# A change to a kernel

A Trainium2 kernel in raw Bass. Each change is traced through the code before it is run; then its result is given, and at the end why.

## The inputs

From the reference program:

~~~python
kernel_name = 'mk_seq_preln_d1_jaxref_r2_58f5d5'
~~~

The reference program's inputs, by name, type and shape:

~~~text
L0_attn_hidden_states: float32 [4, 1024, 1024]
L0_attn_Wq: float32 [1024, 1024]
L0_attn_bq: float32 [1024]
L0_attn_Wk: float32 [1024, 1024]
L0_attn_bk: float32 [1024]
L0_attn_Wv: float32 [1024, 1024]
L0_attn_bv: float32 [1024]
L0_ffn_weight: float32 [1024, 1024]
L0_ffn_scale_weight: float32 [1024]
L0_ffn_bias: float32 [1024]
~~~

## The kernel

This version passes the check below. Parts that the changes do not touch are left out, as marked.

~~~python
from contextlib import ExitStack
import concourse.bass as bass
from concourse import mybir
F32 = mybir.dt.float32
F32R = mybir.dt.float32r
U32 = mybir.dt.uint32
ALU = mybir.AluOpType
ACT = mybir.ActivationFunctionType
AX = mybir.AxisListType
P = 128
BATCH, SEQ, HID, HEADS = 4, 1024, 1024, 16
HD = HID // HEADS
PAIRS = HEADS // 2
KC = HID // P
TILES = SEQ // P
HALF = 512
BLK = 128
STEPS = SEQ // (2 * BLK)
TOPK = 64
EPS = 1e-5
SLICES = 3 * PAIRS
BUFS = SLICES // 2
EVENTS = STEPS + 1
MISC = 4
ROUNDS = BATCH + 1
NEWTON = 3
ROOT_GUESS = 0x5F3759DF
GUESS_LINKS = 5
LN_LINKS = GUESS_LINKS + 3 * NEWTON
SKIP = float(1 << 20)
# ... lines 31 to 36 stand in the diff
HALF_PAIRS = PAIRS // 2
def build(nc, rows_in, cols_in, wstream, bq, bk, bv, scale_ffn, bias_ffn, out):
    q_rows = nc.dram_tensor("q_rows", (SEQ * HEADS, HD), F32, kind="Internal").ap()
    ctx_rows = nc.dram_tensor("ctx_rows", (ROWS, HD), F32, kind="Internal").ap()
    stat_rows = nc.dram_tensor("stat_rows", (BATCH, 2, SEQ), F32, kind="Internal").ap()
    idx_dram = nc.dram_tensor("idx_dram", (BATCH, 2 * HEADS * TOPK), U32, kind="Internal").ap()
    q_tiles = q_rows.rearrange("(t p h) d -> p t (h d)", p=P, h=HEADS)
    ctx_tiles = ctx_rows.rearrange("(t p h) d -> p t (h d)", p=P, h=HEADS)
    out_tiles = out.rearrange("n (t p) c -> (n t) p c", p=P)
    with ExitStack() as ctx:
# ... lines 47 to 49 left out
        def sem(name):
            return ctx.enter_context(nc.semaphore(name))
        xT_hi, xT_lo = sb("xT_hi", [P, KC, SEQ], F32R), sb("xT_lo", [P, KC, SEQ], F32R)
        q_store = sb("q_store", [P, PAIRS, SEQ])
        w_raw = [sb(f"w_raw{b}", [P, KC * P]) for b in range(2)]
        w_hi = [sb(f"w_hi{b}", [P, KC * P], F32R) for b in range(2)]
        w_lo = [sb(f"w_lo{b}", [P, KC * P], F32R) for b in range(2)]
        qT_cur = sb("qT_cur", [P, SEQ])
        q_nat = sb("q_nat", [P, TILES, P])
# ... lines 59 to 65 left out
        x_buf, x_norm = sb("x_buf", [P, 2, HID]), sb("x_norm", [P, 2, HID])
        ident = sb("ident", [P, P])
        bq_c, bk_c, bv_c = sb("bq_c", [P, PAIRS]), sb("bk_c", [P, PAIRS]), sb("bv_c", [P, PAIRS])
        bias_b = sb("bias_b", [P, HID])
# ... lines 70 to 89 left out
        neg_max = sb("neg_max", [P, 4 * EVENTS])
        row_sum, row_inv = sb("row_sum", [P, 4 * EVENTS]), sb("row_inv", [P, 4 * EVENTS])
# ... lines 92 to 94 left out
        g_sum = sb("g_sum", [P, HD])
        g_ctx = sb("g_ctx", [P, PAIRS, HD])
# ... lines 97 to 102 stand in the diff
        pv = ctx.enter_context(nc.psum_tensor("pv", [P, 512], F32))
        misc = ctx.enter_context(nc.psum_tensor("misc", [P, 512], F32))
        score4 = score[:, :].rearrange("p (g k) -> p g k", g=4)
        const_in = sem("const_in"); bias_in = sem("bias_in"); ident_zero = sem("ident_zero"); ident_set = sem("ident_set")
# ... lines 107 to 109 left out
        w_split = [sem(f"w_split{b}") for b in range(2)]
# ... lines 111 to 116 left out
        xT_hi_set = sem("xT_hi_set"); xT_set = sem("xT_set")
        lin_in = [sem(f"lin_in{b}") for b in range(2)]
        ln_set = sem("ln_set"); lin_turned = sem("lin_turned"); lin_hi_set = sem("lin_hi_set"); lin_set = sem("lin_set")
        proj_done = [sem(f"proj_done{h}") for h in range(2)]
        proj_free = [sem(f"proj_free{h}") for h in range(2)]
# ... lines 122 to 125 left out
        q_stored = [sem(f"q_stored{h}") for h in range(2)]
# ... lines 127 to 132 left out
        p_turned = sem("p_turned"); pT_hi_set = sem("pT_hi_set"); pT_set = sem("pT_set")
# ... lines 134 to 138 left out
        ctx_set = sem("ctx_set")
        ctx_stored = [sem(f"ctx_stored{b}") for b in range(2)]
# ... lines 141 to 146 stand in the diff
            return lo, hi, lo - (i * BLK - BLK // 2)
        def groups(s):
# ... lines 149 to 152 left out
            return [(None, 0, 256)]
        def tile_tokens(j):
# ... lines 155 to 160 stand in the diff
        HI_AT = {(6, 4): (0, 1, 2, 3), (6, 5): (4, 5, 6, 7), (7, 0): (0, 1, 2, 3), (7, 1): (4, 5, 6, 7)}
        def column(k):
            return x_buf[:, 1, :] if k == KC - 1 else q_store[:, k, :]
        X_COUNT = 2 * TILES
        score_banks = [score[:, h * 512:h * 512 + 512] for h in range(2)]
        proj_banks, turn_banks = [proj[:, h, :] for h in range(2)], [turn[:, h * 512:h * 512 + 512] for h in range(2)]
# ... lines 167 to 171 left out
        def _(sp):
            for b in range(2):
                sp.sem_inc(q_stored[b], 16)
                sp.sem_inc(o_stored[b], 16)
# ... lines 176 to 204 left out
            def load_last_column(n, following):
                if following:
                    sp.wait_ge(rows_seen, n * TILES + TILES)
                    apart(sp)
                sp.dma_start(x_buf[:, 1, :], cols_in[n * KC + 2 * KC - 1]).then_inc(last_col_in, 16)
# ... lines 210 to 215 left out
            def spread_stats(n):
# ... lines 217 to 220 left out
                for i, dst in enumerate((mean_b, rstd_b)):
                    sp.dma_start(dst, stat_rows[n, i].partition_broadcast(P)).then_inc(stat_in, 16)
# ... lines 223 to 228 stand in the diff
                    sp.dma_start(w_raw[0][:, :], next_slices[0]).then_inc(raw_in[0], 16)
                if hp == HALF_PAIRS:
                    if following:
# ... lines 232 to 237 stand in the diff
                    sp.wait_ge(w_split[1], n * BUFS + PAIRS // 2 + 3 + hp)
                    sp.dma_start(w_raw[1][:, :], next_slices[1]).then_inc(raw_in[1], 16)
                store_ctx(n, hp, 2)
                if hp == HALF_PAIRS - 1 and following:
                    save_stats(n)
                store_ctx(n, hp, 3)
            def batch(n, following):
                sp.wait_ge(xT_set, n * X_COUNT + X_COUNT)
# ... lines 246 to 248 left out
                for i in range(PAIRS):
                    for h in range(2):
# ... lines 251 to 253 left out
                        sp.dma_start(q_tiles[:, 4 * h:4 * h + 4, i * P:i * P + P],
                                     q_nat[:, 4 * h:4 * h + 4, :]).then_inc(q_stored[h], 16)
# ... lines 256 to 258 left out
                for hp in range(PAIRS):
# ... lines 260 to 268 left out
                    if hp == 2:
                        load_last_column(n, following)
            for i in range(2):
                load_slice(0, i)
            sp.dma_start(bias_b[:, :], bias_ffn.partition_broadcast(P)).then_inc(bias_in, 16)
            for i in range(2, 4):
                load_slice(0, i)
            with sp.Fori(0, BATCH - 1) as n:
# ... lines 277 to 301 stand in the diff
                pool.sem_inc(w_split[b], 1)
                pool.sem_inc(ctx_stored[b], 16)
            pool.sem_inc(ctx_set, STEPS)
            pool.memset(ident[:, :], 0.0).then_inc(ident_zero, 1)
            pool.wait_ge(ident_zero, 1)
            pool.affine_select(out=ident[:, :], in_=ident[:, :], compare_op=ALU.not_equal, fill=1.0, base=0,
# ... lines 308 to 311 left out
            def split(n, i, b, count, bank=None, done=None):
                pool.wait_ge(raw_in[b], 16 * count + 16)
                if bank is not None:
                    pool.wait_ge(proj_done[bank], done)
                apart(pool)
                pool.tensor_copy(w_hi[b][:, :], w_raw[b][:, :]).then_inc(w_hi_set, 1)
# ... lines 318 to 330 left out
            def normalise(n, hp, s):
                u = n * PAIRS + hp
                pool.wait_ge(inv_set, u * EVENTS + s + 1)
                pool.wait_ge(pv_free, u * EVENTS + s + 2)
                pool.wait_ge(ctx_stored[s % 2], u * (16 * STEPS // 2) + 16 * (s // 2) + 16)
                pool.tensor_tensor(ctx_out[:, s % 2].rearrange("p b h d -> p h b d"),
                                   pv_sum[:, s % 2].rearrange("p (h b) d -> p h b d", h=2),
                                   row_inv[:, 4 * s:4 * s + 4].rearrange("p (h b) -> p h b", h=2).unsqueeze(3)
                                   .broadcast_to([P, 2, 2, HD]),
                                   ALU.mult).then_inc(ctx_set, 1)
# ... lines 341 to 354 left out
            def gather(n, half):
                pool.wait_ge(idx_cols_in, n * 128 + 64 * half + 64)
                if half == 0:
                    for h in range(2):
                        pool.wait_ge(q_stored[h], n * (16 * PAIRS) + 16 * PAIRS + 16)
# ... lines 360 to 364 left out
            def unit(n, hp, key=True, value=True, second_half=False):
# ... lines 366 to 372 left out
                for s in range(STEPS - 1):
                    normalise(n, hp, s)
# ... lines 375 to 380 stand in the diff
                store_rows(n, 0)
                split_even(n, PAIRS + 2)
# ... lines 383 to 385 left out
                with pool.Fori(0, HALF_PAIRS) as hp:
                    unit(n, hp)
# ... lines 388 to 393 stand in the diff
                for b in range(2):
                    pool.wait_ge(ctx_stored[b], (n + 1) * (16 * PAIRS * STEPS // 2) + 16)
                pool.wait_ge(g_set, n * PAIRS + PAIRS)
                apart(pool)
                for hp in range(PAIRS):
                    pool.indirect_dma_start(ctx_rows, bass.IndirectOffsetOnAxis(ap=idx_cols[:, 1, hp:hp + 1], axis=0),
                                            g_ctx[:, hp, :], None, bounds_check=ROWS - 1, oob_is_err=False
                                            ).then_inc(scattered, 16)
                pool.wait_ge(scattered, (n + 1) * (16 * PAIRS))
            for b in range(2):
                split(0, b, b, 0)
            split_even(0, 2)
            split_by_half(0, 3)
# ... lines 407 to 419 stand in the diff
        @block.tensor
        def _(pe):
            pe.wait_ge(ident_set, 1)
            pe.wait_ge(edge_zero, 1)
            def project(b, half, bank, part):
                terms = [(w, x, k) for w, x in ((w_hi, xT_hi), (w_lo, xT_hi), (w_hi, xT_lo)) for k in range(KC)]
                for m in range(12 * part, 12 * part + 12):
                    w, x, k = terms[m]
                    mm = pe.matmul(proj[:, bank, :], w[b][:, k * P:k * P + P], x[:, k, half * HALF:half * HALF + HALF],
                                   start=(m == 0), stop=(m == 23), skip_group_check=True)
                return mm
            def project_half(n, i, half, parts=(0, 1)):
                b = i % 2
                for part in parts:
# ... lines 434 to 437 left out
                    mm = project(b, half, half, part)
                    if part == 1:
                        mm.then_inc(proj_done[half], 1)
            def project_pair(first, count, b, half, part):
                if part == 0:
                    if half == 0:
                        pe.wait_ge(w_split[b], count + 2)
                    pe.wait_ge(proj_free[b], first + half + 1)
                mm = project(b, half, b, part)
                if part == 1:
                    mm.then_inc(proj_done[b], 1)
            def turn_first(t):
                src, bank = q_store[:, t, :], (score_banks, turn_banks)[t % 2]
                pe.wait_ge(xn_set, t + 1)
                for h in range(2):
                    if t >= 2:
                        pe.wait_ge(xT_set, 2 * (t - 2) + h + 1)
                    for k in range(KC // 2):
                        c = h * HALF + k * P
                        mm = pe.transpose(bank[h][:, k * P:k * P + P], src[:, c:c + P], ident[:, :])
# ... lines 458 to 464 left out
            def turn_norms(n, half):
# ... lines 466 to 468 left out
                for t in range(TILES):
                    mm = pe.transpose(score[0:HALF_HEADS, t * P:t * P + P], norms[:, t, heads], ident[:, :])
# ... lines 471 to 498 left out
            def scores(u, s, first):
# ... lines 500 to 503 left out
                for qs, ks, first, stop in ((qT_hi, kT_hi, True, False), (qT_lo, kT_hi, False, False),
                                            (qT_hi, kT_lo, False, True)):
                    for b in range(2):
                        i = 2 * s + b
                        lo, hi, col = window(i)
                        for h in range(2):
                            r = slice(h * HD, h * HD + HD)
                            at = h * 512 + b * 256 + col
                            mm = pe.matmul(score[:, at:at + hi - lo], qs[r, i * BLK:i * BLK + BLK], ks[r, lo:hi],
                                           start=(first and b == 0), stop=stop, skip_group_check=True)
                mm.then_inc(scored, 1)
            def turn_p(u, s):
                for h in range(2):
# ... lines 517 to 519 left out
                    for b in range(2):
                        for c in range(2):
# ... lines 522 to 525 left out
                            mm = pe.transpose(turn[0:rows, col:col + P], probs[:, src:src + rows], ident[:, :])
                    mm.then_inc(p_turned, 1)
            def weigh(u, s):
                pe.wait_ge(pv_free, u * EVENTS + s + 1)
                for h in range(2):
                    pe.wait_ge(pT_set, 2 * (u * EVENTS + s) + h + 1)
                    for b in range(2):
                        g = h * 2 + b
                        for m, (pt, c) in enumerate(((pT_hi, 0), (pT_hi, 1), (pT_lo, 0), (pT_lo, 1))):
                            mm = pe.matmul(pv[:, g * P:g * P + P], pt[:, (g * 2 + c) * P:(g * 2 + c) * P + P],
                                           v_nat[:, 2 * s + b + c, h, :], start=(m == 0), stop=(m == 3))
                mm.then_inc(pv_done, 1)
            def turn_v(u, g, first):
# ... lines 539 to 543 left out
                for j, col in V_GROUPS[g]:
                    a, z = tile_tokens(j)
                    mm = pe.transpose(misc[0:z - a, col:col + P], vT[:, a:z], ident[:, :])
# ... lines 547 to 551 left out
            def global_scores(u):
                pe.wait_ge(m_set, u * MISC + 4)
                for qs, ks, first, stop in ((gq_hi, kT_hi, True, False), (gq_lo, kT_hi, False, False),
                                            (gq_hi, kT_lo, False, True)):
                    for h in range(2):
                        mm = pe.matmul(score[:, h * 512:h * 512 + 512], qs[:, :], ks[:, h * 512:h * 512 + 512],
                                       start=first, stop=stop, skip_group_check=True)
                mm.then_inc(scored, 1)
            def turn_gp(u):
                pe.wait_ge(exp_set, 2 * (u * EVENTS + EVENTS))
                apart(pe)
                for j in range(TILES + 1):
                    a, z = tile_tokens(j)
                    dst = turn[0:z - a, (j - 1) * P:j * P] if 0 < j else misc[0:64, 0:P]
                    mm = pe.transpose(dst, probs[:, a:z], ident[:, :])
                mm.then_inc(p_turned, 2)
            def global_weigh(u):
                pe.wait_ge(pT_set, 2 * (u * EVENTS + EVENTS))
                pe.wait_ge(pv_free, u * EVENTS + EVENTS)
                for m, pt in enumerate((pT_hi, pT_lo)):
                    for j in range(TILES + 1):
                        col = ((j - 1) % (TILES + 1)) * P
# ... lines 574 to 595 stand in the diff
                scores(u, 2, first)
                part(2)
                weigh(u, 1)
                turn_p(u, 2)
                scores(u, 3, first)
                part(3)
# ... lines 602 to 604 left out
                part(4)
                global_scores(u)
                weigh(u, 3)
# ... lines 608 to 613 stand in the diff
                if part == 0 and b == 0:
                    pe.wait_ge(xT_set, (half + 1) * (X_COUNT // 2))
                project_pair(0, 0, b, half, part)
# ... lines 617 to 647 left out
            for b in range(2):
                for part in range(2):
                    opening_q(b, 1, part)
            head(0)
            with pe.Fori(0, BATCH - 1) as n:
# ... lines 653 to 686 stand in the diff
                act.sem_inc(proj_free[h], 1)
            act.wait_ge(ident_set, 1)
            act.copy(probs[:, 0:1], ident[:, 0:1])
            turn8 = turn[:, :].rearrange("p (k t) -> p k t", k=KC)
# ... lines 691 to 696 left out
            def column_hi(n, i, half):
                k, tok = COLS[i], slice(half * HALF, half * HALF + HALF)
                act.wait_ge(col_scaled, n * KC + i + 1)
                if i == 0:
                    act.wait_ge(proj_done[1], n * SLICES + SLICES - 1 + half)
# ... lines 702 to 757 left out
            def exps(u, s):
                for h in range(2):
                    act.wait_ge(max_set, 2 * (u * EVENTS + s) + h + 1)
                    for b in range(2):
                        lo, hi, col = window(2 * s + b)
# ... lines 763 to 771 left out
            def p_hi_out(u, s):
                for h in range(2):
                    act.wait_ge(p_turned, 2 * (u * EVENTS + s) + h + 1)
                    act.copy(pT_hi[:, h * 512:h * 512 + 512], turn[:, h * 512:h * 512 + 512]).then_inc(pT_hi_set, 1)
            def gp_hi_out(u):
                act.wait_ge(p_turned, 2 * (u * EVENTS + EVENTS))
                act.copy(pT_hi[:, 0:1024], turn[:, :])
                act.copy(pT_hi[:, 1024:1152], misc[:, 0:P]).then_inc(pT_hi_set, 2)
            pv4 = pv[:, :].rearrange("p (g d) -> p g d", g=4)
            def pv_lo_out(u, s):
                act.wait_ge(pv_done, u * EVENTS + s + 1)
                act.copy(pv_lo[:, :, :], pv4[:, :, HD:P]).then_inc(pv_lo_set, 1)
            def g_lo_out(u):
# ... lines 785 to 790 stand in the diff
                    if last:
                        if following:
                            early_q_out(n + 1, b, h)
                    elif b == 0:
                        v_out(n, hp + 1, h)
                    else:
                        k_hi_out(n, hp + 1, h)
                def columns(place):
# ... lines 799 to 807 stand in the diff
                out(0, 0)
# ... lines 809 to 823 left out
                if not last:
                    act.wait_ge(scored, u * EVENTS + EVENTS)
# ... lines 826 to 829 left out
                out(0, 1)
# ... lines 831 to 836 stand in the diff
                    for h in range(2):
# ... lines 838 to 866 left out
            act.wait_ge(sums_set, TILES - FIRST)
# ... lines 868 to 877 left out
                    early_q_out(0, hp, h)
# ... lines 879 to 899 stand in the diff
            dve.sem_inc(o_set, 2)
# ... lines 901 to 906 left out
            dve.memset(v_nat[HD:P, 0:TILES + 1:TILES, :, :].bitcast(F32), 0.0).then_inc(edge_zero, 1)
# ... lines 908 to 913 left out
            turn8 = turn[:, :].rearrange("p (k t) -> p k t", k=KC)
# ... lines 915 to 922 left out
            def moments(src, i, last=True, seen=None):
                for half in range(2):
                    stats = dve.bn_stats(ln_stats[:, i, half, :], src[:, half * 512:half * 512 + 512])
                if seen is not None:
                    stats.then_inc(seen, 1)
                elif last:
                    stats.then_inc(ln_step, 1)
            def roots(steps, size=1, at=0, between=None, stages=(0, 1), given=None):
                links = [1 if 0 in stages else GUESS_LINKS]
                link = link_of(steps, links, between)
                var, minus_half, bits, rstd, sq, less = (x[:, at:at + size] for x in (ln_var, ln_minus_half, ln_bits, ln_rstd,
                                                                                      ln_sq, ln_less))
                if 0 in stages:
                    dve.wait_ge(ln_step, steps + 1)
                    apart(dve)
                    if given is not None:
                        last = given()
                    else:
                        for i in range(at, at + size):
                            last = dve.bn_aggr(ln_mv[:, i, :], ln_stats[:, i, :, :].rearrange("p a b -> p (a b)"))
                    link(last)
                    dve.tensor_scalar(minus_half, ln_mv[:, at:at + size, 1], EPS, -0.5, ALU.add, ALU.mult)
                    link(dve.tensor_scalar(var, ln_mv[:, at:at + size, 1], EPS, None, ALU.add))
                    link(dve.tensor_scalar(bits, var.bitcast(U32), 1, None, ALU.logical_shift_right))
                    link(dve.tensor_scalar(rstd.bitcast(U32), bits, -1.0, float(ROOT_GUESS), ALU.mult, ALU.add))
                    assert links[0] == GUESS_LINKS
                if 1 in stages:
                    for _ in range(NEWTON):
                        link(dve.tensor_tensor(sq, rstd, rstd, ALU.mult))
                        link(dve.tensor_tensor(less, sq, minus_half, ALU.mult))
                        link(dve.scalar_tensor_tensor(rstd, less, 1.5, rstd, ALU.add, ALU.mult))
                    assert links[0] == LN_LINKS
            def normalise(src, dst, i, done):
                dve.tensor_scalar(dst, src, ln_mv[:, i, 0:1], ln_rstd[:, i:i + 1], ALU.subtract, ALU.mult).then_inc(done, 1)
            FIRST_STEPS = 2 * LN_LINKS
            ROW_STEPS = (BATCH - 1) * LN_LINKS
# ... lines 959 to 1055 left out
            def v_lo_out(u, g):
                dve.wait_ge(m_hi_set, u * MISC + g + 1)
                for rows, j, step, count, col in V_PIECES[g]:
                    tiles = slice(j, j + step * (count - 1) + 1, step)
                    last = dve.tensor_tensor(v_nat[0:rows, tiles, :, HD:P],
# ... lines 1061 to 1082 left out
            def p_lo_out(u, s):
                for h in range(2):
                    cols = slice(h * 512, h * 512 + 512)
# ... lines 1086 to 1100 left out
            def pv_sums(u, s):
                dve.wait_ge(pv_lo_set, u * EVENTS + s + 1)
                dve.wait_ge(ctx_set, u * STEPS + s + STEPS - 1)
                dve.tensor_tensor(pv_sum[:, s % 2], pv4[:, :, 0:HD], pv_lo[:, :, :], ALU.add).then_inc(pv_free, 1)
# ... lines 1105 to 1111 left out
            def g_out(n, u, hp):
                dve.wait_ge(pv_lo_set, u * EVENTS + EVENTS)
                dve.tensor_tensor(g_sum[0:64, :], pv4[0:64, 0, 0:HD], pv_lo[0:64, 0, :], ALU.add)
                dve.tensor_tensor(g_sum[64:P, :], pv4[64:P, 1, 0:HD], pv_lo[64:P, 0, :], ALU.add).then_inc(pv_free, 1)
# ... lines 1116 to 1121 stand in the diff
                    if k < len(top):
                        top_find(n, 1, top[k])
                        if top[k] == TOP_STEPS - 1:
                            top_rows(n, 1)
                def columns(place):
                    for i in SCALE_AT.get((hp, place), ()):
# ... lines 1128 to 1137 stand in the diff
                inverses(u, 0)
                top_norms(1)
# ... lines 1140 to 1144 left out
                inverses(u, 1)
                top_norms(2)
# ... lines 1147 to 1152 stand in the diff
                top_norms(3)
# ... lines 1154 to 1167 stand in the diff
                pv_sums(u, 3)
# ... lines 1169 to 1174 stand in the diff
                if following and hp < HALF_PAIRS - 1:
                    row_moments(n, hp + 1)
# ... lines 1177 to 1182 stand in the diff
                moments(q_store[:, t, :], t, last=(t == FIRST - 1))
            def first_normalise(t):
                normalise(q_store[:, t, :], q_store[:, t, :], t, xn_set)
            def given_means():
                dve.wait_ge(neg_set, 1)
                dve.tensor_scalar(ln_mv[:, FIRST:TILES, 0], first_neg[:, :], -1.0, None, ALU.mult).then_inc(ln_step, 1)
            def given_variances():
                dve.wait_ge(squares_set, TILES - FIRST)
# ... lines 1191 to 1205 left out
            def batch(n, following):
# ... lines 1207 to 1224 left out
                attend(n, 0, 0, range(3, 9), following)
                attend(n, 1, 0, range(9, 15), following)
                attend(n, 2, 0, range(15, 21), following)
                attend(n, 3, 0, range(21, TOP_STEPS), following)
                for hp in range(HALF_PAIRS, PAIRS):
                    attend(n, hp, 1, (), following)
# ... lines 1231 to 1250 stand in the diff
                if half == 0:
# ... lines 1252 to 1272 stand in the diff
    from concourse.bass_utils import run_bass_kernel_spmd
    nc = bacc.Bacc("TRN2", target_bir_lowering=False, num_devices=1)
    def slices(w):
        return np.asarray(w).reshape(KC, P, PAIRS, P).transpose(2, 1, 0, 3).reshape(PAIRS, P, KC * P)
# ... lines 1277 to 1296 left out
~~~

## The check

Each version is built for the chip and then run in the instruction-level simulator with its race detector on. The run must end, and the outputs must be finite and agree with the reference within bounds. A version can fail by a data race, a semaphore race, a deadlock, NaN or inf, wrong values, a read of memory that it has not written, or a refusal by the build. The simulator fills memory that was never written with NaN and refuses most reads of bytes that still belong to an earlier tile.

## Change 1, to the kernel above

~~~diff
--- before.py
+++ after.py
@@ -31,6 +31,8 @@
 ROWS = BATCH * SEQ * HEADS
 TOKENS = BATCH * SEQ
 OUT_TILES = TOKENS // P
+AHEAD = 2
+REST = OUT_TILES - AHEAD
 TOP_STEPS = 3 * (TOPK // 8)
 TOP_LINKS = TOP_STEPS + 5
 HALF_HEADS = HEADS // 2
@@ -97,6 +99,9 @@
         lin_c, lin_h = q_store[:, 0:2, :], q_store[:, 2:4, :]
         lin_hb, lin_o = q_store[:, 4:6, :], q_store[:, 6:8, :]
         xlT_hi, xlT_lo = [kT_hi, qT_hi], [kT_lo, qT_lo]
+        ahead_h = [x_buf[:, 0, :], x_norm[:, 0, :]]
+        ahead_c = [q_nat[:, :, :].rearrange("p t d -> p (t d)"), qT_cur[:, :]]
+        ahead_hb = [w_raw[b][:, :] for b in range(AHEAD)]
         proj = ctx.enter_context(nc.psum_tensor("proj", [P, 2, 512], F32))
         score = ctx.enter_context(nc.psum_tensor("score", [P, 1024], F32))
         turn = ctx.enter_context(nc.psum_tensor("turn", [P, 1024], F32))
@@ -141,6 +146,12 @@
         g_set = sem("g_set"); scattered = sem("scattered")
         h_set = sem("h_set"); hb_set = sem("hb_set"); lin_done = [sem(f"lin_done{h}") for h in range(2)]
         o_set = sem("o_set")
+        ahead_in = [sem(f"ahead_in{b}") for b in range(AHEAD)]
+        ahead_h_set = sem("ahead_h_set"); ahead_hb_set = sem("ahead_hb_set"); ahead_norm_set = sem("ahead_norm_set")
+        ahead_turned = sem("ahead_turned"); ahead_hi_set = sem("ahead_hi_set"); ahead_split = sem("ahead_split")
+        ahead_done = [sem(f"ahead_done{b}") for b in range(AHEAD)]
+        ahead_out = [sem(f"ahead_out{b}") for b in range(AHEAD)]
+        ahead_stored = sem("ahead_stored")
         o_stored = [sem(f"o_stored{b}") for b in range(2)]
         def window(i):
             lo, hi = max(0, i * BLK - BLK // 2), min(SEQ, (i + 1) * BLK + BLK // 2)
@@ -155,6 +166,8 @@
             return max(0, P * j - 64), min(SEQ, P * j + 64)
         V_GROUPS = [[(0, 0), (8, 128), (1, 256), (2, 384)], [(3, 0), (4, 128), (5, 256), (6, 384)], [(7, 0)]]
         V_PIECES = [[(64, 0, TILES, 2, 0), (P, 1, 1, 2, 256)], [(P, 3, 1, 4, 0)], [(P, 7, 1, 1, 0)]]
+        AHEAD_AT = {(5, 0): ("add", 0), (5, 1): ("add", 1), (5, 2): ("moments", 0), (5, 3): ("moments", 1), (5, 4): ("roots", 0),
+                    (6, 0): ("roots", 1), (6, 2): ("normalise", 0), (6, 3): ("normalise", 1)}
         COLS = list(range(KC - 3)) + [KC - 1, KC - 3, KC - 2]
         SCALE_AT = {(4, 1): (0,), (4, 2): (1,), (4, 3): (2,), (4, 6): (3,), (5, 1): (4,), (5, 2): (5,), (5, 3): (6,), (6, 1): (7,)}
         LO_AT = {(6, 4): (0, 1, 2), (6, 5): (3, 4), (6, 6): (5, 6, 7), (7, 1): (0, 1, 2, 3), (7, 2): (4, 5, 6, 7)}
@@ -223,6 +236,13 @@
             def spread_scale(n):
                 sp.wait_ge(top_step, (n + 1) * (2 * TOP_LINKS))
                 sp.dma_start(rstd_b, scale_ffn.partition_broadcast(P)).then_inc(stat_in, 16)
+            def load_ahead(n):
+                sp.wait_ge(scattered, 16 * PAIRS)
+                for h in range(2):
+                    sp.wait_ge(q_stored[h], (n + 1) * (16 * PAIRS) + 16)
+                for b in range(AHEAD):
+                    sp.dma_start(ahead_h[b], rows_in[b]).then_inc(ahead_in[b], 16)
+                    sp.dma_start(ahead_c[b], ctx_tiles[:, b, :]).then_inc(ahead_in[b], 16)
             def stores(n, hp, next_slices, following):
                 if next_slices:
                     sp.wait_ge(w_split[0], n * BUFS + PAIRS // 2 + 3 + hp)
@@ -232,6 +252,7 @@
                         spread_stats(n)
                     else:
                         spread_scale(n)
+                        load_ahead(n)
                 store_ctx(n, hp, 0)
                 store_ctx(n, hp, 1)
                 if next_slices:
@@ -277,25 +298,31 @@
                 batch(n, True)
             batch(BATCH - 1, False)
             def load_x(t, b):
-                sp.dma_start(x_buf[:, b, :], rows_in[t]).then_inc(lin_in[b], 16)
-                sp.dma_start(lin_c[:, b, :], ctx_tiles[:, t, :]).then_inc(lin_in[b], 16)
+                sp.dma_start(x_buf[:, b, :], rows_in[t + AHEAD]).then_inc(lin_in[b], 16)
+                sp.dma_start(lin_c[:, b, :], ctx_tiles[:, t + AHEAD, :]).then_inc(lin_in[b], 16)
             def load_pair(j):
                 for b in range(2):
                     sp.wait_ge(h_set, 2 * j + b + 1)
                     apart(sp)
                     load_x(2 * j + 2 + b, b)
-            EARLY = (BATCH - 1) * TILES
+            EARLY = (BATCH - 1) * TILES - AHEAD
             sp.wait_ge(scattered, 16 * (BATCH - 1) * PAIRS)
             sp.wait_ge(xT_set, ROUNDS * X_COUNT)
+            sp.wait_ge(ahead_norm_set, 1)
+            sp.wait_ge(ahead_hb_set, 1)
             load_x(0, 0)
             load_x(1, 1)
+            for b in range(AHEAD):
+                sp.wait_ge(ahead_out[b], 2)
+                sp.dma_start(out_tiles[b], ahead_c[b]).then_inc(ahead_stored, 16)
             with sp.Fori(0, EARLY // 2 - 1) as j:
                 load_pair(j)
             sp.wait_ge(scattered, 16 * BATCH * PAIRS)
-            with sp.Fori(EARLY // 2 - 1, OUT_TILES // 2 - 1) as j:
+            with sp.Fori(EARLY // 2 - 1, REST // 2 - 1) as j:
                 load_pair(j)
             for b in range(2):
-                sp.wait_ge(o_stored[b], 16 + 16 * OUT_TILES // 2)
+                sp.wait_ge(o_stored[b], 16 + 16 * REST // 2)
+            sp.wait_ge(ahead_stored, 16 * AHEAD)
         @block.gpsimd
         def _(pool):
             for b in range(2):
@@ -375,6 +402,10 @@
                 if value:
                     split_value(n, hp)
                 normalise(n, hp, STEPS - 1)
+            def add_bias_ahead(n, b):
+                pool.wait_ge(ahead_h_set, b + 1)
+                pool.wait_ge(w_split[b], (n + 1) * BUFS + 1)
+                pool.tensor_tensor(ahead_hb[b], ahead_h[b], bias_b[:, :], ALU.add).then_inc(ahead_hb_set, 1)
             def batch(n, following):
                 for i in range(4, PAIRS + 2):
                     split_by_half(n, i)
@@ -388,6 +419,10 @@
                 unit(n, HALF_PAIRS, second_half=True)
                 unit(n, PAIRS - 3)
                 unit(n, PAIRS - 2, value=following)
+                if not following:
+                    pool.wait_ge(bias_in, 16)
+                    for b in range(AHEAD):
+                        add_bias_ahead(n, b)
                 unit(n, PAIRS - 1, key=following, value=following)
                 if following:
                     split_by_half(n, SLICES + 3)
@@ -407,13 +442,12 @@
             with pool.Fori(0, BATCH - 1) as n:
                 batch(n, True)
             batch(BATCH - 1, False)
-            pool.wait_ge(bias_in, 16)
             def add_bias(t, b):
                 pool.wait_ge(h_set, t + 1)
                 pool.tensor_tensor(lin_hb[:, b, :], lin_h[:, b, :], bias_b[:, :], ALU.add).then_inc(hb_set, 1)
             add_bias(0, 0)
             add_bias(1, 1)
-            with pool.Fori(1, OUT_TILES // 2) as j:
+            with pool.Fori(1, REST // 2) as j:
                 for b in range(2):
                     pool.wait_ge(o_set, 4 * j + 2 * b)
                     add_bias(2 * j + b, b)
@@ -574,22 +608,69 @@
                         mm = pe.matmul(pv[:, 0:256], pt[:, col:col + P], v_nat[:, j, :, :].rearrange("p h d -> p (h d)"),
                                        start=(m == 0 and j == 0), stop=(m == 1 and j == TILES))
                 mm.then_inc(pv_done, 1)
+            def turn_lin(t, b):
+                pe.wait_ge(ln_set, t + 1)
+                if not (isinstance(t, int) and t == 0):
+                    pe.wait_ge(lin_set, t)
+                for k in range(KC):
+                    mm = pe.transpose(turn[:, k * P:k * P + P], x_norm[:, b, k * P:k * P + P], ident[:, :])
+                mm.then_inc(lin_turned, 1)
+            def linear(t, b, half):
+                if half == 0:
+                    pe.wait_ge(lin_set, t + 1)
+                pe.wait_ge(o_set, 2 * t + half + 1)
+                if isinstance(t, int) and t == 0:
+                    pe.wait_ge(ahead_out[half], 2)
+                terms = [(x, w, k) for x, w in ((xlT_hi, xT_hi), (xlT_lo, xT_hi), (xlT_hi, xT_lo)) for k in range(KC)]
+                for m, (x, w, k) in enumerate(terms):
+                    mm = pe.matmul(proj[:, half, :], x[b][:, k * P:k * P + P], w[:, k, half * 512:half * 512 + 512],
+                                   start=(m == 0), stop=(m == 23), skip_group_check=True)
+                mm.then_inc(lin_done[half], 1)
+            def turn_ahead(b):
+                pe.wait_ge(ahead_norm_set, b + 1)
+                if b == 0:
+                    pe.wait_ge(pT_set, 2 * ((BATCH * PAIRS - 1) * EVENTS))
+                else:
+                    pe.wait_ge(ahead_split, b)
+                for k in range(KC):
+                    mm = pe.transpose(turn[:, k * P:k * P + P], ahead_c[b][:, k * P:k * P + P], ident[:, :])
+                mm.then_inc(ahead_turned, 1)
+            def linear_ahead(b, half, part):
+                if part == 0:
+                    if half == 0:
+                        pe.wait_ge(ahead_split, b + 1)
+                        pe.wait_ge(proj_free[b], BATCH * SLICES + 1)
+                    else:
+                        pe.wait_ge(ahead_out[b], half)
+                mm = project(b, half, b, part)
+                if part == 1:
+                    mm.then_inc(ahead_done[b], 1)
             def attend(n, hp, following=True, last=False):
                 u = n * PAIRS + hp
                 first = n * SLICES + PAIRS + 2 * hp
+                ahead = last and not following
                 def part(k):
-                    if not following:
-                        return
                     if last and k % 4 == 0:
                         pe.wait_ge(xT_set, (n + 1) * X_COUNT + (k // 4 + 1) * (X_COUNT // 2))
-                    project_pair(first + 2, n * BUFS + PAIRS // 2 + 1 + hp, (k // 2) % 2, k // 4, k % 2)
+                    if ahead:
+                        linear_ahead((k // 2) % 2, k // 4, k % 2)
+                    else:
+                        project_pair(first + 2, n * BUFS + PAIRS // 2 + 1 + hp, (k // 2) % 2, k // 4, k % 2)
+                if ahead:
+                    turn_ahead(0)
                 scores(u, 0, first)
                 turn_v(u, 0, first)
                 part(0)
+                if ahead:
+                    turn_ahead(1)
                 turn_v(u, 1, first)
+                if ahead:
+                    part(1)
+                    pe.wait_ge(ahead_split, AHEAD)
                 turn_p(u, 0)
                 scores(u, 1, first)
-                part(1)
+                if not ahead:
+                    part(1)
                 turn_v(u, 2, first)
                 weigh(u, 0)
                 turn_p(u, 1)
@@ -608,6 +689,9 @@
                 part(5)
                 turn_gp(u)
                 part(6)
+                if ahead:
+                    pe.wait_ge(pT_set, 2 * (u * EVENTS + EVENTS))
+                    turn_lin(0, 0)
                 part(7)
                 global_weigh(u)
             def opening_q(b, half, part):
@@ -653,34 +737,20 @@
                 rest(n, True)
                 head(n + 1)
             rest(BATCH - 1, False)
-            def turn_lin(t, b):
-                pe.wait_ge(ln_set, t + 1)
-                if not (isinstance(t, int) and t == 0):
-                    pe.wait_ge(lin_set, t)
-                for k in range(KC):
-                    mm = pe.transpose(turn[:, k * P:k * P + P], x_norm[:, b, k * P:k * P + P], ident[:, :])
-                mm.then_inc(lin_turned, 1)
-            def linear(t, b, half):
-                if half == 0:
-                    pe.wait_ge(lin_set, t + 1)
-                pe.wait_ge(o_set, 2 * t + half + 1)
-                terms = [(x, w, k) for x, w in ((xlT_hi, xT_hi), (xlT_lo, xT_hi), (xlT_hi, xT_lo)) for k in range(KC)]
-                for m, (x, w, k) in enumerate(terms):
-                    mm = pe.matmul(proj[:, half, :], x[b][:, k * P:k * P + P], w[:, k, half * 512:half * 512 + 512],
-                                   start=(m == 0), stop=(m == 23), skip_group_check=True)
-                mm.then_inc(lin_done[half], 1)
-            turn_lin(0, 0)
-            pe.wait_ge(xT_set, ROUNDS * X_COUNT)
-            with pe.Fori(0, OUT_TILES // 2 - 1) as j:
+            for b in range(2):
+                linear(b, b, 0)
+                turn_lin(b + 1, 1 - b)
+                linear(b, b, 1)
+            with pe.Fori(1, REST // 2 - 1) as j:
                 for b in range(2):
                     linear(2 * j + b, b, 0)
                     turn_lin(2 * j + b + 1, 1 - b)
                     linear(2 * j + b, b, 1)
-            linear(OUT_TILES - 2, 0, 0)
-            turn_lin(OUT_TILES - 1, 1)
-            linear(OUT_TILES - 2, 0, 1)
-            linear(OUT_TILES - 1, 1, 0)
-            linear(OUT_TILES - 1, 1, 1)
+            linear(REST - 2, 0, 0)
+            turn_lin(REST - 1, 1)
+            linear(REST - 2, 0, 1)
+            linear(REST - 1, 1, 0)
+            linear(REST - 1, 1, 1)
         @block.scalar
         def _(act):
             for h in range(2):
@@ -785,6 +855,13 @@
                 act.wait_ge(pv_done, u * EVENTS + EVENTS)
                 act.copy(pv_lo[0:64, 0, :], pv4[0:64, 0, HD:P])
                 act.copy(pv_lo[64:P, 0, :], pv4[64:P, 1, HD:P]).then_inc(pv_lo_set, 1)
+            def lin_hi(t, b):
+                act.wait_ge(lin_turned, t + 1)
+                act.copy(xlT_hi[b][:, :].rearrange("p (k t) -> p k t", k=KC), turn8).then_inc(lin_hi_set, 1)
+            def ahead_hi(b):
+                act.wait_ge(ahead_turned, b + 1)
+                act.wait_ge(proj_done[b], BATCH * SLICES)
+                act.copy(w_hi[b][:, :].rearrange("p (k t) -> p k t", k=KC), turn8).then_inc(ahead_hi_set, 1)
             def attend(n, hp, following=True, early=False, last=False):
                 u = n * PAIRS + hp
                 def out(b, h):
@@ -799,9 +876,13 @@
                     if early or last:
                         for i in HI_AT.get((hp, place), ()):
                             column_hi(n, i, int(last))
+                if last and not following:
+                    ahead_hi(0)
                 v_hi_out(u, 0)
                 exps(u, 0)
                 columns(0)
+                if last and not following:
+                    ahead_hi(1)
                 v_hi_out(u, 1)
                 p_hi_out(u, 0)
                 exps(u, 1)
@@ -831,6 +912,8 @@
                 gp_hi_out(u)
                 columns(6)
                 out(1, 1)
+                if last and not following:
+                    lin_hi(0, 0)
                 g_lo_out(u)
             def batch(n, following):
                 for hp in range(2):
@@ -879,21 +962,17 @@
             with act.Fori(0, BATCH - 1) as n:
                 batch(n, True)
             batch(BATCH - 1, False)
-            def lin_hi(t, b):
-                act.wait_ge(lin_turned, t + 1)
-                act.copy(xlT_hi[b][:, :].rearrange("p (k t) -> p k t", k=KC), turn8).then_inc(lin_hi_set, 1)
             def store_out(t, b):
                 act.wait_ge(o_set, 2 * t + 4)
                 apart(act)
-                act.dma_start(out_tiles[t], lin_o[:, b, :]).then_inc(o_stored[b], 16)
-            lin_hi(0, 0)
+                act.dma_start(out_tiles[t + AHEAD], lin_o[:, b, :]).then_inc(o_stored[b], 16)
             lin_hi(1, 1)
-            with act.Fori(0, OUT_TILES // 2 - 1) as j:
+            with act.Fori(0, REST // 2 - 1) as j:
                 for b in range(2):
                     store_out(2 * j + b, b)
                     lin_hi(2 * j + b + 2, b)
             for b in range(2):
-                store_out(OUT_TILES - 2 + b, b)
+                store_out(REST - 2 + b, b)
         @block.vector
         def _(dve):
             dve.sem_inc(pv_free, 1)
@@ -1116,6 +1195,50 @@
                 dve.wait_ge(pv_free, u * EVENTS + EVENTS + 1)
                 dve.tensor_scalar(g_ctx[:, bass.ds(hp, 1), :].rearrange("p a d -> p (a d)"), g_sum[:, :],
                                   row_inv[:, 4 * STEPS:4 * STEPS + 1], None, ALU.mult).then_inc(g_set, 1)
+            def ahead_norm(what, k):
+                steps = FIRST_STEPS + ROW_STEPS
+                if what == "add":
+                    dve.wait_ge(ahead_in[k], 32)
+                    dve.tensor_tensor(ahead_h[k], ahead_h[k], ahead_c[k], ALU.add).then_inc(ahead_h_set, 1)
+                elif what == "moments":
+                    dve.wait_ge(ahead_h_set, k + 1)
+                    moments(ahead_h[k], k, last=(k == AHEAD - 1))
+                elif what == "roots":
+                    roots(steps, AHEAD, stages=(k,))
+                else:
+                    normalise(ahead_h[k], ahead_c[k], k, ahead_norm_set)
+            def ahead_lo(b):
+                dve.wait_ge(ahead_hi_set, b + 1)
+                lo, hi = (x[b][:, :].rearrange("p (k t) -> p k t", k=KC) for x in (w_lo, w_hi))
+                dve.tensor_tensor(lo, turn8, hi.bitcast(F32), ALU.subtract).then_inc(ahead_split, 1)
+            def out_ahead(b, half):
+                cols = slice(half * HALF, half * HALF + HALF)
+                dve.wait_ge(ahead_done[b], half + 1)
+                dve.wait_ge(ahead_turned, b + 1)
+                dve.wait_ge(ahead_hb_set, b + 1)
+                dve.tensor_tensor(ahead_c[b][:, cols], proj[:, b, :], ahead_hb[b][:, cols], ALU.add).then_inc(ahead_out[b], 1)
+            def lin_moments(t, b, turn2):
+                dve.wait_ge(lin_in[b], 32 * turn2 + 32)
+                if not (isinstance(t, int) and t < 2):
+                    dve.wait_ge(hb_set, t - 1)
+                    dve.wait_ge(lin_turned, t - 1)
+                dve.tensor_tensor(lin_h[:, b, :], x_buf[:, b, :], lin_c[:, b, :], ALU.add).then_inc(h_set, 1)
+                dve.wait_ge(h_set, t + 1)
+                moments(lin_h[:, b, :], 0)
+            def lin_roots(t):
+                roots(FIRST_STEPS + ROW_STEPS + LN_LINKS + t * LN_LINKS)
+            def lin_normalise(t, b):
+                if isinstance(t, int) and t == 0:
+                    dve.wait_ge(ahead_hb_set, AHEAD)
+                normalise(lin_h[:, b, :], x_norm[:, b, :], 0, ln_set)
+            def lin_norm(t, b, turn2):
+                lin_moments(t, b, turn2)
+                lin_roots(t)
+                lin_normalise(t, b)
+            def lin_lo(t, b):
+                dve.wait_ge(lin_hi_set, t + 1)
+                lo, hi = (x[b][:, :].rearrange("p (k t) -> p k t", k=KC) for x in (xlT_lo, xlT_hi))
+                dve.tensor_tensor(lo, turn8, hi.bitcast(F32), ALU.subtract).then_inc(lin_set, 1)
             def attend(n, hp, half, top=(), following=True):
                 u, last = n * PAIRS + hp, hp == PAIRS - 1
                 def top_norms(k):
@@ -1128,10 +1251,17 @@
                         column_scale(n, i, following)
                     for i in LO_AT.get((hp, place), ()):
                         column_lo(n, i, int(last))
+                    if not following and (hp, place) in AHEAD_AT:
+                        ahead_norm(*AHEAD_AT[hp, place])
+                ahead = last and not following
+                if ahead:
+                    ahead_lo(0)
                 maxima(u, 0)
                 v_lo_out(u, 0)
                 top_norms(0)
                 columns(0)
+                if ahead:
+                    ahead_lo(1)
                 v_lo_out(u, 1)
                 p_lo_out(u, 0)
                 maxima(u, 1)
@@ -1147,6 +1277,8 @@
                 columns(2)
                 pv_sums(u, 1)
                 p_lo_out(u, 2)
+                if ahead:
+                    out_ahead(0, 0)
                 maxima(u, 3)
                 inverses(u, 2)
                 pad_q(n, u, hp, half)
@@ -1154,14 +1286,20 @@
                 if following and hp == HALF_PAIRS - 1:
                     row_roots(n, 0)
                 columns(3)
+                if ahead:
+                    lin_moments(0, 0, 0)
                 pv_sums(u, 2)
                 gq_lo_out(u)
                 p_lo_out(u, 3)
+                if ahead:
+                    out_ahead(1, 0)
                 inverses(u, 3)
                 top_norms(4)
                 if following and hp == HALF_PAIRS - 1:
                     row_roots(n, 1)
                 columns(4)
+                if ahead:
+                    lin_roots(0)
                 global_maxima(u)
                 if not last:
                     k_lo_out(n, hp + 1, 0)
@@ -1169,6 +1307,9 @@
                 if not last:
                     split_q(u + 1, hp + 1)
                 columns(5)
+                if ahead:
+                    lin_normalise(0, 0)
+                    out_ahead(0, 1)
                 gp_lo_out(u)
                 inverses(u, STEPS)
                 top_norms(5)
@@ -1177,6 +1318,9 @@
                 columns(6)
                 if not last:
                     k_lo_out(n, hp + 1, 1)
+                if ahead:
+                    lin_lo(0, 0)
+                    out_ahead(1, 1)
                 g_out(n, u, hp)
             def first_moments(t):
                 dve.wait_ge(first_in[t % 4], 16 * (t // 4) + 16)
@@ -1231,20 +1375,6 @@
             with dve.Fori(0, BATCH - 1) as n:
                 batch(n, True)
             batch(BATCH - 1, False)
-            def lin_norm(t, b, turn2):
-                dve.wait_ge(lin_in[b], 32 * turn2 + 32)
-                if not (isinstance(t, int) and t < 2):
-                    dve.wait_ge(hb_set, t - 1)
-                    dve.wait_ge(lin_turned, t - 1)
-                dve.tensor_tensor(lin_h[:, b, :], x_buf[:, b, :], lin_c[:, b, :], ALU.add).then_inc(h_set, 1)
-                dve.wait_ge(h_set, t + 1)
-                moments(lin_h[:, b, :], 0)
-                roots(FIRST_STEPS + ROW_STEPS + t * LN_LINKS)
-                normalise(lin_h[:, b, :], x_norm[:, b, :], 0, ln_set)
-            def lin_lo(t, b):
-                dve.wait_ge(lin_hi_set, t + 1)
-                lo, hi = (x[b][:, :].rearrange("p (k t) -> p k t", k=KC) for x in (xlT_lo, xlT_hi))
-                dve.tensor_tensor(lo, turn8, hi.bitcast(F32), ALU.subtract).then_inc(lin_set, 1)
             def lin_out(t, b, half, turn2):
                 cols = slice(half * 512, half * 512 + 512)
                 dve.wait_ge(lin_done[half], t + 1)
@@ -1252,21 +1382,19 @@
                     dve.wait_ge(hb_set, t + 1)
                     dve.wait_ge(o_stored[b], 16 * turn2 + 16)
                 dve.tensor_tensor(lin_o[:, b, cols], proj[:, half, :], lin_hb[:, b, cols], ALU.add).then_inc(o_set, 1)
-            lin_norm(0, 0, 0)
-            lin_lo(0, 0)
             lin_norm(1, 1, 0)
-            with dve.Fori(0, OUT_TILES // 2 - 1) as j:
+            with dve.Fori(0, REST // 2 - 1) as j:
                 for b in range(2):
                     lin_out(2 * j + b, b, 0, j)
                     lin_lo(2 * j + b + 1, 1 - b)
                     lin_norm(2 * j + b + 2, b, j + 1)
                     lin_out(2 * j + b, b, 1, j)
-            last = OUT_TILES // 2 - 1
-            lin_out(OUT_TILES - 2, 0, 0, last)
-            lin_lo(OUT_TILES - 1, 1)
-            lin_out(OUT_TILES - 2, 0, 1, last)
-            lin_out(OUT_TILES - 1, 1, 0, last)
-            lin_out(OUT_TILES - 1, 1, 1, last)
+            last = REST // 2 - 1
+            lin_out(REST - 2, 0, 0, last)
+            lin_lo(REST - 1, 1)
+            lin_out(REST - 2, 0, 1, last)
+            lin_out(REST - 1, 1, 0, last)
+            lin_out(REST - 1, 1, 1, last)
 def kernel(**inputs):
     import numpy as np
     import concourse.bacc as bacc
~~~

### Trace

1. Hunks in order.
- Constants: AHEAD=2, REST=30.
- Aliases: ahead_h = x_buf[:,0], x_norm[:,0]; ahead_c = q_nat, qT_cur; ahead_hb = w_raw[0], w_raw[1].
- New semaphores ahead_*; table AHEAD_AT at pairs 5 and 6.
- SP: load_ahead at hp==4 of the last batch; load_x shifted by AHEAD; EARLY=22; new waits ahead of load_x(0,0); stores of two ahead tiles; final waits.
- Pool: add_bias_ahead before the last unit; the bias_in wait moves there; loop to REST//2=15.
- PE: turn_lin and linear move up; turn_ahead and linear_ahead enter attend; turn_lin(0,0) inside it; tail loop from 1 to 14.
- ACT: ahead_hi, with lin_hi(0,0) inside attend; out tile index shifted.
- DVE: ahead_norm, ahead_lo, out_ahead; lin_moments(0,0,0), lin_roots(0), lin_normalise(0,0), lin_lo(0,0) inside the last attend; the tail starts at lin_norm(1,1,0).

2. load_ahead. Does ctx of tiles 0 and 1 exist? Both belong to batch 0, and `sp.wait_ge(scattered, 16 * PAIRS)` needs 128, which batch 0's eight scatters supply. q_nat is released by q_stored at 4*128+16=528, counting the initial 16. Other readers of qT_cur stand in lines left out, so that alias stays unproved. Each ahead_in[b] gets two DMAs, 32 in all, and DVE waits for the full 32.

3. The ln_step chain. `moments(..., last=(k == AHEAD - 1))` gives one increment; stage 0 takes links to 5, and stage 1 adds 9, making 14 = LN_LINKS. lin_roots starts at FIRST_STEPS+ROW_STEPS+14, so the counts meet.

4. Pool. w_split[b] must reach 4*12+1=49. PE's last project_pair half-0 wait is count+2 with count=36+4+1+6=47, thus 49 as well. By then w_raw[b] has been split for the last time, so ahead_hb may take it. bias_in is still waited for before the first read of bias_b.

5. PE start of the last unit, u=31, with STEPS=4 and EVENTS=5. turn_ahead(0) waits pT_set ≥ 2*31*5=310, meaning that all earlier readers of turn are finished. ahead_hi(b) waits proj_done[b] ≥ 96, so w_hi[b] has no pending matmul; w_lo follows through ahead_hi_set. linear_ahead waits proj_free[b] ≥ 97 = 1+96. The xT_set waits are 72 and 80; half 0 is complete from pair 6, half 1 after place 2 of pair 7. turn_p(u,0) comes behind ahead_split ≥ 2. Could this prologue block? ACT reaches ahead_hi(1) after v_hi_out(0) and exps(0), whose PE producers turn_v(0) and scores(0) precede turn_ahead(1), and maxima(0) stands before ahead_lo(1) on DVE. It does not.

6. Bank reuse in proj. Parts 0,1 are b=0 half 0; 2,3 are b=1 half 0; 4,5 are b=0 half 1; 6,7 are b=1 half 1. Part 4 waits ahead_out[0] ≥ 1 and part 6 waits ahead_out[1] ≥ 1. DVE's out_ahead(0,0) sits after p_lo_out(u,2), before either of those.

7. The moved lin_moments. DVE now runs in the last attend: columns(3), then `lin_moments(0, 0, 0)`, then `pv_sums(u, 2)`. Its first line is `dve.wait_ge(lin_in[b], 32 * turn2 + 32)`, i.e. lin_in[0] ≥ 32. Who increments lin_in? Only load_x on SP. In the printed SP stream `load_x(0, 0)` stands after `batch(BATCH - 1, False)`, behind waits for scattered, xT_set, ahead_norm_set and ahead_hb_set. The question is whether SP can leave batch(3) while DVE stands here.

8. SP's batch loops `for hp in range(PAIRS)`, and stores(n,hp,...) issues store_ctx for s=0,1,2,3. The calling lines 260-268 and the body of store_ctx are left out. The printed counts still bound them: pool waits ctx_stored[b] ≥ 4*(16*8*4/2)+16=1040 after the last unit, which is 64 stores per buffer, 128 in all = 32 units × 4. After batch(3) SP prints no ctx store, so those for u=31 lie inside batch(3), ahead of load_x.

9. Can the store of (31,2) be issued before its data? Its data come from pool's normalise(n,7,2), whose wait is `pv_free ≥ u*EVENTS + s + 2` = 155+4=159. pv_free holds the initial 1 plus 5 per earlier unit, 156 on entry; pv_sums(0) and (1) raise it to 158. The 159th comes from pv_sums(31,2), which stands behind lin_moments on the same DVE stream. A store that transfers ctx_out correctly must be held for that normalise, and a wait on SP stalls everything after it, since DMA engines do not wait on semaphores (the Trainium skill's page "DMA: Bandwidth & Descriptors").

10. The cycle closes: DVE waits lin_in[0]=32; SP's load_x(0,0) sits after store_ctx(3,7,2); that store needs normalise(7,2); pool waits pv_free=159; DVE supplies it only after lin_moments. The old program called lin_norm(0,0,0) after batch(BATCH-1), with all pv_sums already done, so this edge is new.

11. Might something else release lin_in[0]? Its printed increments are only the two in load_x, 16 each; load_ahead uses ahead_in instead. No initial sem_inc on lin_in is visible. SP's load_x was not moved into stores alongside load_ahead.

12. Remaining places. lin_normalise(0,0) overwrites x_norm[:,0] only after ahead_hb_set ≥ 2, so pool has read ahead_h[1]. load_x(0,0) rewrites x_buf[:,0] after ahead_norm_set ≥ 1 and ahead_hb_set ≥ 1. linear(0,...) waits ahead_out[half] ≥ 2 before reusing proj. Tail loops: PE covers tiles 0,1, then 2..27, then 28,29; DVE has 14 trips and then the two last tiles; o_stored ends at 16+240=256. These totals agree.

13. Weighing: the qT_cur alias is only unproved, while the DVE–SP–pool circle through lin_in, ctx_set and pv_free does not depend on timing. It is met in unit 31, before any tail output. The forecast is that the run stops with DVE waiting on lin_in[0], SP on the third ctx store of the last unit, and pool on pv_free.

Verdict before the run: it deadlocks (chance of passing: 6 in 100).

### Result

The version deadlocked.

~~~text
DeadlockException: Deadlock detected!
simulate(): machine quiescent with 20 timeline(s) still parked — deadlock:
  Core 0: PL waits for DVE, DVE waits for SP, SP waits for PL.
  The program has branches, so an instruction said to be still to come may never run.
  Core 0: PL is stuck at I-1756 (EventSemaphore, just before kernel.py:363): pv_free (Sem179) is 158 and must be >= 159. DVE I-9444 (TensorTensor, kernel.py:1183) would add 
~~~

## Trying a fix

Steps 7 to 10 found this fault. Pool holds 158 and needs 159, which is `normalise(n, 7, 2)`. The cut message puts the missing add in a DVE TensorTensor, by the count `pv_sums(31, 2)`, queued behind `lin_moments(0, 0, 0)`. With `load_x(0, 0)` left behind SP's batch, that call must follow `pv_sums(u, 3)`, on which SP's last context store rests.

~~~diff
--- before.py
+++ after.py
@@ -1287,6 +1287,4 @@
                     row_roots(n, 0)
                 columns(3)
-                if ahead:
-                    lin_moments(0, 0, 0)
                 pv_sums(u, 2)
                 gq_lo_out(u)
@@ -1299,6 +1297,4 @@
                     row_roots(n, 1)
                 columns(4)
-                if ahead:
-                    lin_roots(0)
                 global_maxima(u)
                 if not last:
@@ -1309,4 +1305,6 @@
                 columns(5)
                 if ahead:
+                    lin_moments(0, 0, 0)
+                    lin_roots(0)
                     lin_normalise(0, 0)
                     out_ahead(0, 1)
~~~

With `pv_free` at 160 before DVE waits on `lin_in[0]`, pool can finish both remaining normalisations, and SP likely leaves its batch and issues `load_x(0, 0)`. The tile still enters during the last unit, and its `ln_step` counts keep their order. PE needs `ln_set` only at `turn_lin(0, 0)`, after part 6. The risks are a left-out SP wait after the last context store, and a later race, such as the unproved `qT_cur` alias, that the deadlock hid. Chance of passing: 80 in 100.

The patched version passed the check.

The run confirms that moving `lin_moments(0, 0, 0)` and `lin_roots(0)` behind `pv_sums(u, 3)` ends the deadlock with values in bounds; the patched version was not run on a chip. This cures the fault: DVE's wait no longer precedes what feeds it. The moments no longer come ahead of `pv_sums(u, 2)`, nor the roots ahead of `global_maxima(u)`. Issuing `load_x(0, 0)` on SP ahead of its wait for pool might be another mend. That SP's batch ends on the last context store was a guess at left-out lines.

## Why change 1 failed

The rule comes from code and message: an in-order stream cannot reach an increment placed behind its own unmet wait, so if the wait's feeder, here on another engine, depends on that increment, neither can go on.

Before the change, the wait for `lin_in[0]` stood in DVE's tail, after `batch(BATCH - 1, False)`. Every `pv_sums` was then already done, so SP could finish its context stores and load the tile.

A chip would hang too (not run): the debugging page of the Trainium skill lists unsatisfiable semaphore waits as a cause of hangs.

The trace in hindsight. The forecast was right, with the right cause: steps 7, 9 and 10 decide the case and hold. Step 8 inferred from the 1040 total that the last stores lie inside the batch, and step 9 that they are held for pool; the `store_ctx` body and the calling lines 260-268 are left out, and the message's "SP waits for PL" confirms the dependence. The doubt of step 2 about `qT_cur` is eased: the patched version keeps that alias and passed, which settles the simulator only.

To carry over. When a wait moves earlier in one engine's stream, find the instruction that feeds it on the other queue, and check that nothing ahead of that feeder needs an increment which now stands behind the moved wait.
